# A change to a kernel

A Trainium2 kernel in raw Bass. Each change is traced through the code before it is run; then its result is given, and at the end why.

## The inputs

From the reference program:

~~~python
kernel_name = 'mk_perceiver_d2_seqx_r4_c86b9d'
~~~

The reference program's inputs, by name, type and shape:

~~~text
x: float32 [32, 64, 256]
ctx_768: float32 [32, 256, 192]
mask_BxS2_bk0: bool [32, 256]
L0_xattn_W_q: float32 [256, 512]
L0_xattn_W_k: float32 [192, 512]
L0_xattn_W_v: float32 [192, 512]
L0_xattn_W_o: float32 [512, 256]
L0_xattn_b_o: float32 [256]
L0_attn_wq: float32 [256, 256]
L0_attn_wk_a: float32 [64, 256]
L0_attn_wk_b: float32 [256, 64]
L0_attn_wv_a: float32 [64, 256]
L0_attn_wv_b: float32 [256, 64]
L0_attn_wo: float32 [256, 256]
L0_ffn_weight: float32 [256, 256]
L0_ffn_ln_gamma: float32 [256]
L0_ffn_ln_beta: float32 [256]
L1_xattn_Wq: float32 [256, 256]
L1_xattn_bq: float32 [256]
L1_xattn_Wk: float32 [256, 192]
L1_xattn_bk: float32 [256]
L1_xattn_Wv: float32 [256, 192]
L1_xattn_bv: float32 [256]
L1_xattn_Wo: float32 [256, 256]
L1_xattn_bo: float32 [256]
L1_attn_ln_scale: float32 [256]
L1_attn_ln_bias: float32 [256]
L1_attn_W_hidden: float32 [256, 1024]
L1_attn_b_hidden: float32 [1024]
L1_attn_W_qk: float32 [256, 128]
L1_attn_b_qk: float32 [128]
L1_attn_os_weight: float32 [2, 128]
L1_attn_os_bias: float32 [2, 128]
L1_attn_W_out: float32 [512, 256]
L1_attn_b_out: float32 [256]
L1_ffn_router_w: float32 [160, 256]
L1_ffn_expert_bias: float32 [160]
L1_ffn_w_gate: float32 [160, 128, 256]
L1_ffn_w_down: float32 [160, 256, 128]
L1_ffn_w_gate_shared: float32 [128, 256]
L1_ffn_w_down_shared: float32 [256, 128]
~~~

## The kernel

This version passes the check below. Parts that the changes do not touch are left out, as marked.

~~~python
from contextlib import ExitStack
from math import sqrt
import numpy as np
import concourse.bass as bass
from concourse import mybir
F32 = mybir.dt.float32
I32 = mybir.dt.int32
U32 = mybir.dt.uint32
U8 = mybir.dt.uint8
ALU = mybir.AluOpType
ACT = mybir.ActivationFunctionType
AX = mybir.AxisListType
P = 128
BATCHES, SEQ, DIM = 32, 64, 256
CTX, CDIM = 256, 192
TILES = BATCHES * SEQ // P
H0, D0 = 8, 64
H1, D1 = 16, 16
TOKENS = BATCHES * SEQ
EXPERTS, TOPK, INTER = 160, 8, 128
BLOCKS = -(-((TOKENS * TOPK + EXPERTS * (P - 1)) // P) // 4) * 4
ROWS = BLOCKS * P
PAIRS = TOKENS * TOPK
PAGES = (PAIRS + EXPERTS * (P - 1)) // P
EARLY = 8
PAGE_BITS = 16
WIDE = 272
NEG = -3.4028234663852886e38
class Chain:
    def __init__(self, nc, ctx, eng, name):
        self.eng, self.sem, self.n = eng, ctx.enter_context(nc.semaphore(name)), 0
    def link(self, ins):
        self.n += 1
        ins.then_inc(self.sem, 1)
        self.eng.wait_ge(self.sem, self.n)
    def reset(self):
        if self.n:
            self.eng.sem_clear(self.sem)
        self.n = 0
# ... lines 40 to 53 left out
def bc(ap, axis, n):
    shape = list(ap.shape)
    shape[axis] = n
    return ap.broadcast_to(shape)
def phase2_weights(a, sb):
    loads = []
    def const(dst, src):
        loads.append((dst, src))
    def weights(name, rows, cols, p=P):
        w = sb(name, [p, rows // p, cols])
        const(w[:, :, :], a[name].rearrange("(c p) n -> p c n", p=p))
        return w
    def spread(name, n):
        w = sb(name, [P, n])
        const(w[:, :], bc(a[name].rearrange("(a n) -> a n", a=1), 0, P))
        return w
    def column(name, n):
        w = sb(name, [P, n])
        const(w[:, :], a[name])
        return w
    wf = weights("wf", DIM, DIM)
    wqd, wod = weights("wqd", DIM, DIM), weights("wod", DIM, DIM)
    wka, wkb = weights("wka2", P, DIM), weights("wkb2", P, DIM)
# ... lines 77 to 97 left out
    def __init__(self, nc, sem, name, plan):
        self.name, self.plan = name, plan
        self.sem = {e: sem(f"{name}_{e}") for e in ("pe", "dve", "act", "pool")}
        self.per, self.at = plan.get(name, ({e: 0 for e in self.sem}, {}))
        self.n, self.seen = {}, {}
    def done(self, i, e, ins, event):
        n = self.n.setdefault(i, {k: 0 for k in self.sem})
        n[e] += 1
        assert self.at.get(event, (e, n[e])) == (e, n[e]) and not any(v[e] for k, v in self.n.items() if k > i), (self.name, event, i)
        self.seen[event] = (e, n[e])
        self.plan[self.name] = (n, self.seen)
        ins.then_inc(self.sem[e], 1)
    def wait(self, eng, events, i):
        if i >= 0:
            e, k = max(self.at.get(event, ("pe", 1)) for event in ([events] if isinstance(events, str) else events))
            eng.wait_ge(self.sem[e], i * self.per[e] + k)
def weave(parts):
    due = []
    for start, part in parts:
        due.append([start + next(part), len(due), start, part])
    while due:
        due.sort()
        first = due[0]
        at = next(first[3], None)
        if at is None:
            due.remove(first)
        else:
            first[0] = max(first[0], first[2] + at)
def later_keys(nc, a, G, D, bank, cT, kT, vv, weights, s_ctx):
    pe, act, sp = nc.tensor, nc.scalar, nc.sync
    wka, wkb, wva, wvb, bkd = weights
    def keys_values(i, banks_free=None):
        z = i % 2
        yield -6.24
        G.wait(sp, "v3", i - 2)
        sp.dma_start(cT[z][:, :, :], a["ctx2"][i]).then_inc(s_ctx[z], 16)
        yield 8.64
        pe.wait_ge(s_ctx[z], (i // 2 + 1) * 16)
        if i == 0:
            banks_free()
        for m in range(2):
            D.wait(pe, f"e{4 + m}", i - 1)
            pe.matmul(bank[m][:, :], wka[:, 0, m * P:(m + 1) * P], cT[z][:, 0, :], start=True, stop=False)
        yield 13.06
        for m in range(2):
            r = slice(64 * m, 64 * m + 64)
            G.done(i, "pe", pe.matmul(bank[m][:, :], wkb[r, 0, m * P:(m + 1) * P], cT[z][r, 1, :], start=False, stop=True), f"k{m}")
        for m in range(2):
            yield (1.78, 15.72)[m]
            G.wait(act, f"k{m}", i)
            D.wait(act, "s1", i - 2)
            G.done(i, "act", act.activation(kT[z][:, m, :], bank[m][:, :], ACT.Identity, bias=bkd[:, m:m + 1]), f"k{m}e")
        yield -239.21
        for m in range(2):
            D.wait(pe, f"e{6 + m}", i - 1)
        for t in range(2):
            yield (-151.75, 20.80)[t]
            cols = slice(t * DIM, (t + 1) * DIM)
            for m in range(2):
                q = 2 * m + t
                pe.matmul(bank[2 + m][:, cols], cT[z][:, 0, q * P:(q + 1) * P], wva[:, 0, :], start=True, stop=False)
            for m in range(2):
                q, r = 2 * m + t, slice(64 * m, 64 * m + 64)
                G.done(i, "pe", pe.matmul(bank[2 + m][:, cols], cT[z][r, 1, q * P:(q + 1) * P], wvb[r, 0, :], start=False, stop=True), f"v{q}")
        for m in range(2):
            yield (21.90, -289.55)[m]
            G.wait(act, f"v{2 * m + 1}", i)
            D.wait(act, "pv", i - 2)
            G.done(i, "act", act.copy(vv[z][:, 2 * m:2 * m + 2, :], bank[2 + m][:, :].rearrange("p (c n) -> p c n", c=2)), f"v{m}e")
    return keys_values
def phase2(nc, a, turns, keys_values, routes, rings, sem, bank, X, XN, ident, small, dchain, pool_waits, resident, kT, vv, qs, qb, bg2, sc):
# ... lines 169 to 172 left out
    with ph:
        def sb(name, shape, dt=F32):
            return ph.enter_context(nc.sbuf_tensor(name, shape, dt))
        def pair(name, shape, dt=F32):
            return [sb(f"{name}{z}", shape, dt) for z in range(2)]
# ... lines 178 to 213 left out
        before = pair("before", [P, EXPERTS])
# ... lines 215 to 237 left out
        pe.wait_ge(s_max, 2)
        pe.matmul(bank[7][:, 0:1], ones[0:1, 0, :], sc[0:1, 3:4], start=True, stop=True).then_inc(s_max, 1)
        dve.wait_ge(s_max, 3)
        link(dve.tensor_copy(sc[:, 2:3], bank[7][:, 0:1]))
# ... lines 242 to 250 left out
        C, D, E, F, R, G = turns
        V, W, Y = (Count(nc, sem, n) for n in ("common_turn", "common_up", "common_down"))
        def halves(b):
            return b[:, 0:2 * P].rearrange("p (c n) -> p c n", c=2)
        def mean_var(S, i, st, x, name, scale=1.0, shift=1e-5):
            link(dve.bn_stats(st[:, 0:6], x))
            link(dve.bn_aggr(st[:, 6:8], st[:, 0:6]))
            S.done(i, "dve", dve.tensor_scalar(st[:, 8:9], st[:, 7:8], scale, shift, ALU.mult, ALU.add), name)
        def power(st):
            return pool.tensor_tensor(st[:, 9:10], st[:, 8:9], small[:, 0:1], ALU.pow)
# ... lines 261 to 564 left out
        def grow(j):
            R.wait(pool, "spot", j)
            R.wait(pool, "ids", j - 1)
            pool.tensor_scalar(grown[:, 0, :], need[:, :], float(P), None, ALU.mult)
            step(pool.tensor_tensor(grown[:, 1, :], need[:, :], fresh[:, 1, :], ALU.mult))
            pool.tensor_tensor(room[:, :], room[:, :], grown[:, 0, :], ALU.add)
            pool.tensor_tensor(lift[:, :], lift[:, :], grown[:, 0, :], ALU.add)
            R.done(j, "pool", pool.tensor_tensor(origin[:, :], origin[:, :], grown[:, 1, :], ALU.add), "grown")
        def stage_f(j):
# ... lines 574 to 643 left out
            for k in range(TOPK):
                yield (47.60, -147.38, -265.62, -402.66, -929.45, -425.55, -194.73, -197.20)[k]
                R.wait(pool, "ids", j)
                pool.indirect_dma_start(out=xs_d, out_offset=bass.IndirectOffsetOnAxis(ap=slot_id[z][:, k:k + 1], axis=0),
                                        in_=xw[z][:, k, :], in_offset=None, bounds_check=last_row, oob_is_err=False).then_inc(s_rows[z], 16)
            if j == TILES - 1:
                grow(j)
        def first_weights():
            yield -20.90
            sp.wait_ge(s_rows[0], 16 * TOPK)
            with nc.allow_non_contiguous_dma(reason="one word of each page"):
                sp.dma_start(todo_row[0:1, 0:EARLY], page_words(xs_d)[0:1, 0:EARLY, :].rearrange("p q o -> p (q o)")).then_inc(s_todo, 16)
            sp.wait_ge(s_todo, 16)
            D.wait(sp, "pv", TILES - 1)
            for r in range(EARLY):
                load_weights(sp, a, todo_row, r, w[r], s_w[r])
        def common_in():
            for n in range(TILES // 2):
                yield 1.60 * n
                if n == 0:
                    D.wait(sp, [f"pT{u}" for u in range(8)], TILES - 1)
                V.wait(sp, "pe", n - 3)
                for z in range(2):
                    sp.wait_ge(s_xf[z], (n + 1) * 16)
                sp.dma_start(ex[:, 5 + n % 3, :].rearrange("p (g n) -> p g n", g=2), xf_d.rearrange("(q g p) n -> q p g n", g=2, p=P)[n]).then_inc(s_common[n % 3], 16)
# ... lines 669 to 682 left out
        def common_up():
            for n in range(TILES // 2):
                yield 2.20 * n
                V.wait(pe, "act", n)
                W.wait(pe, "act", n - 2)
                for c in range(2):
                    last = pe.matmul(bank[2 + n % 2][:, 0:DIM], wgs[:, c, :], ex[:, n % 2, c * DIM:(c + 1) * DIM], start=(c == 0), stop=(c == 1))
                W.done("pe", last)
                W.wait(act, "pe", n)
                Y.wait(act, "pe", n - 2)
                W.done("act", act.activation(ex[:, 4, n % 2 * DIM:n % 2 * DIM + DIM], bank[2 + n % 2][:, 0:DIM], ACT.Silu))
        def common_down():
            for n in range(TILES // 2):
                yield 2.20 * n
                if n == 0:
                    D.wait(pe, "norm", TILES - 1)
                    E.wait(pe, ("x4", "x5"), TILES - 1)
                W.wait(pe, "act", n)
                Y.wait(pe, "dve", n - 3)
                for z in range(2):
                    at = n % 2 * DIM + z * P
                    last = pe.matmul(bank[4 + n % 3][:, z * DIM:(z + 1) * DIM], ex[:, 4, at:at + P], wds[:, 0, :], start=True, stop=True)
                Y.done("pe", last)
        def common_out():
            for n in range(TILES // 2):
                yield 2.20 * n
                Y.wait(dve, "pe", n)
                Y.done("dve", dve.tensor_tensor(X[:, 2 * n:2 * n + 2, :], bank[4 + n % 3][:, :].rearrange("p (g n) -> p g n", g=2), X[:, 2 * n:2 * n + 2, :], ALU.add))
# ... lines 711 to 722 left out
    def __init__(self, nc, sem, name):
        self.sem = {e: sem(f"{name}_{e}") for e in ("pe", "dve", "act")}
    def done(self, e, ins):
        ins.then_inc(self.sem[e], 1)
    def wait(self, eng, e, b):
        if b >= 0:
            eng.wait_ge(self.sem[e], b + 1)
def page_words(xs_d):
    return xs_d.rearrange("(q p) w -> p q w", p=P)[:, :, DIM + 1:DIM + 2]
def load_weights(sp, a, todo_row, q, dst, s_w):
    e = sp.value_load(todo_row[0:1, q:q + 1].bitcast(U32))
    sp.dma_start(dst, a["wexp"][bass.ds(e, 1)].rearrange("a p n -> (a p) n"), bounds_check="skip_entire_dma").then_inc(s_w, 16)
def experts(nc, a, sem, bank, ident, todo_row, xs_d, y_d, X, tops, rates, spots, wts, spare, rings, dchain, out):
    pe, dve, act, pool, sp = nc.tensor, nc.vector, nc.scalar, nc.gpsimd, nc.sync
    DEEP = 8
    UP, DOWN, AHEAD, STRIDE, WEIGHED = 2, 4, 6, 87, 12
    DOUBLES = 16
    ex, pT, xw, slot_id, w, xgT, h, s_rows, s_todo, s_w = rings
    ph = ExitStack()
    with ph:
        xg = ph.enter_context(nc.sbuf_tensor("xg", [P, DOUBLES, 2, WIDE], F32))
        y = ph.enter_context(nc.sbuf_tensor("y", [P, DEEP, DIM], F32))
        zw = ph.enter_context(nc.sbuf_tensor("zw", [P, TILES, TOPK], F32))
        total = ph.enter_context(nc.sbuf_tensor("total", [P, 4, TILES], F32))
        junk = ph.enter_context(nc.sbuf_tensor("junk", [P, 2, EXPERTS], F32))
# ... lines 748 to 753 left out
        T, U, D = (Count(nc, sem, n) for n in ("turn", "up", "down"))
# ... lines 755 to 759 left out
        def load(b):
            z = b % DEEP
            D.wait(sp, "pe", b - DEEP)
            load_weights(sp, a, todo_row, 2 * steps[b // 2] + b % 2, w[z], s_w[z])
        def load_rows(d):
            gone = d - DOUBLES
            if gone >= 0:
                T.wait(act, "pe", 2 * gone + 1)
                b = 2 * gone + 1
                act.wait_ge(s_y[b % DEEP], (b // DEEP + 1) * 16)
            act.dma_start(xg[:, d % DOUBLES, :, :], doubles[steps[d]]).then_inc(s_g[d % DOUBLES], 16)
        def turn(b):
            z, bk = b % DEEP, bank[b % 4]
            d = b // 2
            pe.wait_ge(s_g[d % DOUBLES], (d // DOUBLES + 1) * 16)
            T.wait(pe, "dve", b - 4)
            for c in range(2):
                last = pe.transpose(bk[:, c * P:(c + 1) * P], xg[:, d % DOUBLES, b % 2, c * P:(c + 1) * P], ident[:, :])
            T.done("pe", last)
            T.wait(dve, "pe", b)
            U.wait(dve, "pe", b - DEEP)
            T.done("dve", dve.tensor_copy(xgT[z][:, :, :], bk[:, 0:2 * P].rearrange("p (c n) -> p c n", c=2)))
        def up(b):
            z, bk = b % DEEP, bank[4 + b % 2]
            pe.wait_ge(s_w[z], (b // DEEP + 1) * 16)
            T.wait(pe, "dve", b)
            U.wait(pe, "act", b - 2)
            for c in range(2):
                last = pe.matmul(bk[:, 0:P], w[z][:, c * P:(c + 1) * P], xgT[z][:, c, :], start=(c == 0), stop=(c == 1))
            U.done("pe", last)
            U.wait(act, "pe", b)
            D.wait(act, "pe", b - DEEP)
            U.done("act", act.activation(h[z][:, :], bk[:, 0:P], ACT.Silu))
        def down(b):
# ... lines 794 to 803 left out
            pool.indirect_dma_start(out=y_d, out_offset=bass.IndirectOffsetOnAxis(ap=who, axis=0), in_=y[:, z, :],
                                    in_offset=None, bounds_check=last_pair, oob_is_err=False).then_inc(s_y[z], 16)
        def weigh(b):
            t, k = divmod(b, WEIGHED)
# ... lines 808 to 824 left out
        def spread(n):
            if n == 0:
                act.wait_ge(s_wts, 1)
            t, k = diags[n // TOPK], n % TOPK
            act.activation(diag[n], ident[:, :], ACT.Copy, scale=wts[:, t, k:k + 1]).then_inc(s_diag, 1)
# ... lines 830 to 853 left out
        RING = len(g)
# ... lines 855 to 875 left out
        for t in diags:
# ... lines 877 to 881 left out
            for k in range(TOPK):
                last = pe.matmul(bk[:, 0:DIM], diag[n * TOPK + k], g[t % RING][:, k, :], start=False, stop=(k == TOPK - 1))
            last.then_inc(s_mix, 1)
        pairs = [t for t in range(TILES) if sums[t] == "d"]
        for i in range(0, len(pairs), 2):
            for k in range(TOPK):
                for z in range(2):
                    t = pairs[i + z]
                    if k == 0:
# ... lines 891 to 893 left out
                        prev = X[:, t, :]
                    else:
                        dve.wait_ge(s_sum[z], i // 2 * TOPK + k)
                        prev = y[:, 2 * ((i + z) % 4) + (k - 1) % 2, :]
# ... lines 898 to 900 left out
        for t in range(TILES):
            n = place[t]
            if sums[t] == "p":
                act.wait_ge(s_mix, n + 1)
                act.copy(X[:, t, :], bank[n % 4][:, 0:DIM]).then_inc(s_copy, 1)
                act.wait_ge(s_copy, n + 1)
                act.dma_start(outs[t], X[:, t, :]).then_inc(s_out, 16)
            else:
                act.wait_ge(s_sum[n % 2], (n // 2 + 1) * TOPK)
                act.dma_start(outs[t], y[:, 2 * (n % 4) + (TOPK - 1) % 2, :]).then_inc(s_o[n % 4], 16)
# ... lines 911 to 913 left out
def phase1_weights(a, sb):
    groups = {"k": [], "q": [], "m": [], "v": [], "o": []}
    def load(group, name, shape, dst, src):
        buf = sb(name, shape)
        groups[group].append((dst(buf), src))
        return buf
    whole = lambda w: w[:, :]
    wka = load("k", "wk0a", [P, 512], whole, a["wk0a"])
    wkb = load("k", "wk0b", [P, 512], whole, a["wk0b"])
    wq = load("q", "wq0", [P, 2, 512], lambda w: w[:, :, :], a["wq0"].rearrange("(c p) n -> p c n", p=P))
    bo = load("m", "bo0", [P, DIM], whole, bc(a["bo0"].rearrange("(a n) -> a n", a=1), 0, P))
# ... lines 925 to 932 left out
    groups["o"].append((wraw[:, 0:2, :], a["wqs"].rearrange("(c p) n -> p c n", p=P)))
    groups["o"].append((wraw[0:64, 2, :], a["wkb"]))
    wlb = load("o", "wlb", [P, DIM], lambda w: w[64:128, :], a["wvb"])
    wla = load("o", "wla", [P, 2, P], lambda w: w[:, :, 0:64], a["wka"].rearrange("(c p) n -> p c n", p=P))
    groups["o"].append((wla[:, :, 64:128], a["wva"].rearrange("(c p) n -> p c n", p=P)))
    wos = load("o", "wos", [P, 2, DIM], lambda w: w[:, :, :], a["wos"].rearrange("(c p) n -> p c n", p=P))
    gam = load("o", "gam", [P, DIM], whole, bc(a["gam"].rearrange("(a n) -> a n", a=1), 0, P))
    bet = load("o", "bet", [P, DIM], whole, bc(a["bet"].rearrange("(a n) -> a n", a=1), 0, P))
    rope = load("o", "rope", [P, 2 * P], whole, bc(a["c_rope"], 0, P))
    return (wka, wkb, wq, bo, mk, wva, wvb, wo, wraw, wlb, wla, wos, gam, bet, rope, pTB), groups
def phase1(nc, a, plan, keys_values, sem, bank, X, XN, ident, head, small, dchain, resident, loads, prepared, sc, amaxes, xs_d):
    pe, dve, act, pool, sp = nc.tensor, nc.vector, nc.scalar, nc.gpsimd, nc.sync
    ph = ExitStack()
    with ph:
        def sb(name, shape, dt=F32):
            return ph.enter_context(nc.sbuf_tensor(name, shape, dt))
        def pair(name, shape, dt=F32):
            return [sb(f"{name}{z}", shape, dt) for z in range(2)]
        (wka, wkb, wq, bo, mk, wva, wvb, wo, wraw, wlb, wla, wos, gam, bet, rope, pTB), groups = phase1_weights(a, sb)
        tern, wf, wod = resident[0], resident[1], resident[3]
        bqd, bvd, bod, bg, bqk, cones = (resident[k] for k in (8, 10, 11, 16, 18, 28))
# ... lines 954 to 956 left out
        idle = sb("idle", [1, 2])
        cT = pair("cT1", [P, 2, 512])
        kT, cN = pair("kTA", [P, 4, 512]), pair("cNA", [P, 4, CDIM])
        stA = sb("stA", [P, 16])
        xnA = sb("xnA", [P, DIM])
# ... lines 962 to 967 left out
        pT = sb("pTA", [P, 4, 2, 2, P])
        low, high = pair("mixlow", [P, 2, 256]), pair("mixhigh", [P, 4, 2, 64])
        oT = sb("oTA", [P, 4, P])
        x1 = pair("x1", [P, DIM])
# ... lines 972 to 983 left out
        oTB = sb("oTB", [P, 2, P])
        t3 = sb("t3", [P, 2, DIM])
        s_setup, s_id, s_clear, s_load = sem("s_setup"), sem("s_id"), sem("s_clear"), sem("s_load")
        s_first, s_others = sem("s_first_x"), sem("s_other_x")
# ... lines 988 to 994 left out
        def fetch(queue, group):
            for dst, src in groups[group]:
                queue.dma_start(dst, src).then_inc(s_group[group], 16)
        def fetched(eng, group):
            eng.wait_ge(s_group[group], 16 * len(groups[group]))
# ... lines 1000 to 1007 left out
        for p in range(2):
            pool.memset(high[p][:, :, :, :], 0.0).then_inc(s_setup, 1)
        pool.memset(zeros[:, 0:DIM], 0.0).then_inc(s_setup, 1)
        pool.memset(zeros[:, DIM:DIM + 1].bitcast(U32), PAIRS).then_inc(s_setup, 1)
        pool.memset(zeros[:, DIM + 1:WIDE].bitcast(U32), EXPERTS).then_inc(s_setup, 1)
        for e in (dve, act, pool):
            e.wait_ge(s_setup, 7)
        K, Q, A, B = (Turns(nc, sem, n, plan) for n in ("K", "Q", "A", "B"))
        def mean_var(S, i, st, x, name, scale=1.0, shift=1e-5):
            link(dve.bn_stats(st[:, 0:6], x))
            link(dve.bn_aggr(st[:, 6:8], st[:, 0:6]))
            S.done(i, "dve", dve.tensor_scalar(st[:, 8:9], st[:, 7:8], scale, shift, ALU.mult, ALU.add), name)
        def power(st):
            return pool.tensor_tensor(st[:, 9:10], st[:, 8:9], small[:, 0:1], ALU.pow)
        def keys(i):
            z = i % 2
            yield -287.91
            K.wait(sp, "k3", i - 2)
            sp.dma_start(cT[z][:, :, :], a["ctx2"][i]).then_inc(s_ctx[z], 16)
            A.wait(sp, ("low0", "low1"), i - 2)
            sp.dma_start(cN[z][:, :, :], a["ctxn"][i]).then_inc(s_nat[z], 16)
            if i == 0:
                fetch(sp, "v")
                fetch(sp, "o")
                sp.dma_start(X[:, 1:TILES, :], xs[:, 1:TILES, :]).then_inc(s_others, 16)
            if i == 1:
                for dst, src in loads:
                    sp.dma_start(dst, src).then_inc(s_load, 16)
            for p in range(2):
                yield (8.91, -208.03)[p]
                if p == 0:
                    if i == 0:
                        fetched(pe, "k")
                    pe.wait_ge(s_ctx[z], (i // 2 + 1) * 16)
                for m in (2 * p, 2 * p + 1):
                    A.wait(pe, f"{('low', 'high')[m % 2]}{p}e", i - 1)
                    pe.matmul(bank[m][:, :], wka[:, m * P:(m + 1) * P], cT[z][:, 0, :], start=True, stop=False)
            for p in range(2):
                yield (15.24, -17.35)[p]
                for m in (2 * p, 2 * p + 1):
                    r = slice(64 * (m % 2), 64 * (m % 2) + 64)
                    K.done(i, "pe", pe.matmul(bank[m][:, :], wkb[r, m * P:(m + 1) * P], cT[z][r, 1, :], start=False, stop=True), f"k{m}")
        def keys_out(i):
            z = i % 2
            for m in range(4):
                yield (17.12, -13.34, 20.53, -44.59)[m]
                K.wait(act, f"k{m}", i)
                A.wait(act, "s1", i - 2)
                K.done(i, "act", act.copy(kT[z][:, m, :], bank[m][:, :]), f"k{m}e")
        def queries(i):
            z = i % 2
            yield 9.89
            if i == 0:
                dve.wait_ge(s_first, 16)
                pool.wait_ge(s_first, 16)
            if i == 1:
                dve.wait_ge(s_others, 16)
                pool.wait_ge(s_others, 16)
            mean_var(Q, i, stA, X[:, i, :], "var")
            yield -641.07
            Q.wait(pool, "var", i)
            Q.done(i, "pool", power(stA), "rstd")
            yield -113.64
            Q.wait(dve, "rstd", i)
            Q.wait(dve, "xnT", i - 1)
            Q.done(i, "dve", dve.tensor_scalar(xnA[:, :], X[:, i, :], stA[:, 6:7], stA[:, 9:10], ALU.subtract, ALU.mult), "xn")
            yield -560.85
            if i == 0:
                fetched(pool, "m")
                fetched(dve, "m")
            A.wait(pool, "x1", i - 2)
            Q.done(i, "pool", pool.tensor_tensor(xb[z][:, :], X[:, i, :], bo[:, :], ALU.add), "xb")
            dve.tensor_scalar(mb[:, :], mk[:, i, :], 1.0, -NEG, ALU.subtract, ALU.mult)
            yield -52.07
            Q.wait(pe, "xn", i)
            A.wait(pe, "pT2e", i - 1)
            if i == 0:
                pe.wait_ge(s_id, 16)
            for c in range(2):
                last = pe.transpose(bank[4][:, c * P:(c + 1) * P], xnA[:, c * P:(c + 1) * P], ident[:, :])
            Q.done(i, "pe", last, "xnT")
            yield 13.62
            Q.wait(act, "xnT", i)
            Q.wait(act, "q", i - 1)
            Q.done(i, "act", act.copy(xT[:, :, :], bank[4][:, 0:2 * P].rearrange("p (c n) -> p c n", c=2)), "xT")
            yield -43.15
            if i == 0:
                fetched(pe, "q")
            Q.wait(pe, "xT", i)
            for m in range(4):
                for c in range(2):
                    last = pe.matmul(bank[4][:, m * P:(m + 1) * P], wq[:, c, m * P:(m + 1) * P], xT[:, c, :], start=(c == 0), stop=(c == 1))
            Q.done(i, "pe", last, "q")
            yield 3.78
            Q.wait(act, "q", i)
            A.wait(act, "s1", i - 1)
            Q.done(i, "act", act.copy(qT[:, :, :], bank[4][:, :].rearrange("p (m n) -> p m n", m=4)), "qT")
        def unit(i, j):
            yield (24.05, 25.92, 26.68, 31.27)[j]
# ... lines 1107 to 1126 left out
            yield (27.28, 30.19, 32.08, 33.98)[j]
            A.wait(pool, f"rec{j}", i)
            A.done(i, "pool", pool.tensor_tensor(sm[:, j, :, :], sm[:, j, :, :], bc(rec[:, 2 * j:2 * j + 2].rearrange("p (n o) -> p n o", o=1), 2, 256),
                                                 ALU.mult), f"nrm{j}")
            yield (27.58, 30.49, 32.38, 34.28)[j]
            A.wait(pe, f"nrm{j}", i)
            if j == 0:
                Q.wait(pe, "qT", i)
            elif j == 1:
                A.wait(pe, "x1", i - 1)
            else:
                A.wait(pe, f"pT{j - 2}e", i)
            for n in range(2):
                for c in range(2):
                    at = (2 * n + c) * P
                    last = pe.transpose(bank[4 + j % 2][:, at:at + P], sm[:, j, n, c * P:(c + 1) * P], ident[:, :])
            A.done(i, "pe", last, f"pT{j}")
            yield (-259.75, -51.49, -143.84, -189.52)[j]
            eng, en, copy = ((dve, "dve", dve.tensor_copy), (act, "act", act.copy))[j % 2]
            A.wait(eng, f"pT{j}", i)
            A.wait(eng, ("low0", "low1")[j // 2], i - 1)
            A.done(i, en, copy(pT[:, j, :, :, :].rearrange("p n c q -> p (n c q)"), bank[4 + j % 2][:, :]), f"pT{j}e")
        def attend(i):
            z = i % 2
            for p in range(2):
                yield (18.38, 20.41)[p]
                Q.wait(pe, "qT", i)
                for m in (2 * p, 2 * p + 1):
                    K.wait(pe, f"k{m}e", i)
                for n in range(2):
                    m = 2 * p + n
                    for b in range(2):
                        for g in range(2):
                            rows = slice(64 * g, 64 * g + 64)
                            last = pe.matmul(bank[2 * p + g][64 * b:64 * b + 64, 256 * n:256 * n + 256], qT[rows, m, 64 * b:64 * b + 64],
                                             kT[z][rows, m, 256 * b:256 * b + 256], start=True, stop=True)
                A.done(i, "pe", last, f"s{p}")
        def blend(i, p):
            z = i % 2
            yield (38.10, 41.03)[p]
            for j in (2 * p, 2 * p + 1):
                A.wait(pe, f"pT{j}e", i)
            pe.wait_ge(s_nat[z], (i // 2 + 1) * 16)
            rows = pT[:, 2 * p:2 * p + 2, :, :, :].rearrange("p j n c q -> p (j n) c q")
            for b in range(2):
                for c in range(2):
                    pe.matmul(bank[2 * p][:, 256 * b:256 * b + 256].rearrange("p (h q) -> p h q", h=4), cN[z][:, 2 * b + c, 0:P],
                              rows[:, :, c, 64 * b:64 * b + 64], start=(c == 0), stop=(c == 1))
            for c in range(2):
                for b in range(2):
                    last = pe.matmul(bank[2 * p + 1][64 * b:64 * b + 64, 0:256].rearrange("p (h q) -> p h q", h=4), cN[z][:, 2 * b + c, P:CDIM],
                                     rows[:, :, c, 64 * b:64 * b + 64], start=(c == 0), stop=(c == 1))
            A.done(i, "pe", last, f"low{p}")
            yield (39.30, 42.10)[p]
            A.wait(act, f"low{p}", i)
            A.wait(act, f"head{p}", i - 1)
            A.done(i, "act", act.copy(low[p][:, :, :], bank[2 * p][:, :].rearrange("p (b n) -> p b n", b=2)), f"low{p}e")
            yield (39.30, 42.10)[p]
            A.wait(dve, f"low{p}", i)
            A.wait(dve, f"head{p}", i - 1)
            for b in range(2):
                r = slice(64 * b, 64 * b + 64)
                last = dve.tensor_copy(high[p][r, :, b, :], bank[2 * p + 1][r, 0:256].rearrange("p (h q) -> p h q", h=4))
            A.done(i, "dve", last, f"high{p}e")
            yield (40.60, 43.40)[p]
            if i == 0:
                fetched(pe, "v")
            A.wait(pe, f"low{p}e", i)
            A.wait(pe, f"high{p}e", i)
            A.wait(pe, "pT3e", i)
            for n in range(2):
                for c in range(2):
                    for g in range(2):
                        k, m = 2 * g + n, 2 * p + n
                        cols = slice(D0 * (2 * m + g), D0 * (2 * m + g) + D0)
                        dst = bank[5][64 * g:64 * g + 64, m * P:(m + 1) * P].rearrange("p (b q) -> p b q", b=2)
                        last = pe.matmul(dst, (wva, wvb)[c][:, cols], low[p][:, :, 64 * k:64 * k + 64] if c == 0 else high[p][:, k, :, :],
                                         start=(c == 0), stop=(c == 1))
            A.done(i, "pe", last, f"head{p}")
        def gather(i):
            z = i % 2
            yield 45.00
            A.wait(act, ("head0", "head1"), i)
            A.wait(act, "yp", i - 1)
            A.done(i, "act", act.copy(oT[:, :, :], bank[5][:, :].rearrange("p (m n) -> p m n", m=4)), "oTe")
            yield -21.24
            if i == 0:
                fetched(pe, "o")
            A.wait(pe, "oTe", i)
            for m in range(4):
# ... lines 1217 to 1222 left out
        def latent(i):
# ... lines 1224 to 1242 left out
            B.wait(act, "qk", i - 1)
            B.done(i, "act", act.copy(xTB[:, :, :], bank[6][:, 0:2 * P].rearrange("p (c n) -> p c n", c=2)), "xT")
            yield -244.51
            B.wait(pe, "xT", i)
# ... lines 1247 to 1259 left out
            B.wait(act, "v", i - 1)
            B.done(i, "act", act.copy(lat[:, :], bank[7][:, 0:P]), "late")
            yield -150.07
            B.wait(pe, "late", i)
            for m in range(2):
                last = pe.matmul(bank[6][:, 256 + m * P:256 + (m + 1) * P], wlb[0:64, m * P:(m + 1) * P], lat[0:64, :], start=True, stop=True)
            B.done(i, "pe", last, "qk")
            wv = wlb[64:128, :].rearrange("p (u h d) -> p h u d", u=8, h=2)
            for b in range(2):
                for h in range(2):
                    last = pe.matmul(bank[7][64 * h:64 * h + 64, b * P:(b + 1) * P].rearrange("p (u d) -> p u d", u=8), lat[64:128, 64 * b:64 * b + 64],
                                     wv[:, h, :, :], start=True, stop=True)
            B.done(i, "pe", last, "v")
            yield 34.65
# ... lines 1274 to 1291 left out
        def half(i, f):
            yield (38.72, 39.32)[f]
            for c in (2 * f, 2 * f + 1):
# ... lines 1295 to 1298 left out
                for m in range(2):
                    for b in range(2):
                        at = 256 * f + P * m
                        last = pe.matmul(bank[6 + c % 2][64 * b:64 * b + 64, at:at + P], qTB[rows, m, 64 * b:64 * b + 64],
                                         kx[rows, m, b, :, :].rearrange("p h n -> p (h n)"), start=True, stop=True)
                B.done(i, "pe", last, f"s{c}")
            for c in (2 * f, 2 * f + 1):
                yield (-348.73, -70.43, 32.36, -233.36)[c]
                src = bank[6 + c % 2][:, 256 * f:256 * f + 256].rearrange("p (h n) -> p h n", h=4)
                B.wait(dve, f"s{c}", i)
                link(dve.tensor_reduce(negm[:, c, :], src, AX.X, ALU.max, negate=True))
                B.wait(dve, f"pT{f}", i - 1)
                B.done(i, "dve", dve.tensor_tensor(pB[:, c, :].rearrange("p (h n) -> p h n", h=4), src,
# ... lines 1312 to 1329 left out
            B.wait(act, "pv", i - 1)
            B.done(i, "act", act.copy(pTB[:, 4 * f:4 * f + 4, :], bank[6 + f][:, :].rearrange("p (n q) -> p n q", n=4)), f"pT{f}e")
        def project(i):
            z = i % 2
# ... lines 1334 to 1345 left out
            for m in range(2):
                for b in range(2):
                    for c in range(4):
                        u, n = 4 * m + c, 4 * (c // 2) + 2 * (c % 2) + m
                        last = pe.matmul(bank[6][32 * c:32 * c + 32, P * m + 64 * b:P * m + 64 * b + 64], vx[:, b, u, :],
                                         pTB[:, n, 64 * b:64 * b + 64], start=True, stop=True)
            B.done(i, "pe", last, "pv")
            B.wait(pe, "recx", i)
# ... lines 1354 to 1358 left out
            B.wait(act, "ot", i - 1)
            B.done(i, "act", act.copy(recT[:, :], bank[7][:, 0:DIM]), "recTe")
            yield -156.31
            B.wait(dve, "pv", i)
# ... lines 1363 to 1379 left out
            yield -272.43
            link(dve.scalar_tensor_tensor(out=t3[:, 0, :], in0=X[:, i, :], scalar=stB[:, 6:7], in1=gam[:, :], op0=ALU.subtract, op1=ALU.mult))
            yield -263.40
            B.wait(dve, "rstd3", i)
            link(dve.scalar_tensor_tensor(out=XN[:, i, :], in0=t3[:, 0, :], scalar=stB[:, 9:10], in1=bet[:, :], op0=ALU.mult, op1=ALU.add))
            B.done(i, "dve", dve.tensor_reduce(amaxes[:, i:i + 1], XN[:, i, :], AX.X, ALU.max, apply_absolute_value=True), "xn3")
        def clearing():
            for i in range(TILES):
                yield 28.0 * i
                if i == 0:
                    act.wait_ge(s_setup, 7)
                act.dma_start(spaces[i], bc(zeros[:, :].rearrange("p (q m) -> p q m", q=1), 1, BLOCKS // TILES)).then_inc(s_clear, 16)
        def rotate():
            yield -19.74
            fetched(dve, "o")
            cos, sin = rope[:, 0:P], rope[:, P:2 * P]
            for dst, src, np_ in ((wqs[:, 0, :], wraw[:, 0, :], P), (wqs[:, 1, :], wraw[:, 1, :], P), (wlb[0:64, :], wraw[0:64, 2, :], 64)):
                yield 114.24
                s4 = src.rearrange("p (n t) -> p t n", t=2)
                d4 = dst.rearrange("p (n t) -> p t n", t=2)
                tmp, tmp2 = t3[0:np_, 0, 0:P], t3[0:np_, 0, P:2 * P]
                dve.tensor_tensor(tmp, s4[:, 1, :], sin[0:np_], ALU.mult)
                link(dve.tensor_tensor(tmp2, s4[:, 0, :], cos[0:np_], ALU.mult))
                dve.tensor_tensor(d4[:, 0, :], tmp2, tmp, ALU.subtract)
                tmp, tmp2 = t3[0:np_, 1, 0:P], t3[0:np_, 1, P:2 * P]
                dve.tensor_tensor(tmp, s4[:, 0, :], sin[0:np_], ALU.mult)
                link(dve.tensor_tensor(tmp2, s4[:, 1, :], cos[0:np_], ALU.mult))
                link(dve.tensor_tensor(d4[:, 1, :], tmp2, tmp, ALU.add))
            dve.memset(idle[:, 1:2], 0.0).then_inc(s_rot, 1)
        def prepare():
            yield -7.07
            for e in (dve, pe):
                e.wait_ge(s_load, 16 * len(loads))
            dve.tensor_reduce(sc[:, 0:1], wf[:, :, :], AX.XY, ALU.add, apply_absolute_value=True).then_inc(s_prep, 1)
            dve.tensor_scalar(bqd[:, :], bqd[:, :], 0.25, None, ALU.mult).then_inc(s_prep, 1)
            dve.tensor_scalar(bqk[:, :], bqk[:, :], 0.5, None, ALU.mult)
            dve.tensor_scalar(qs[:, :], head[:, :], 0.25, None, ALU.mult)
            dve.tensor_scalar(bg2[:, :], bg[:, :], 0.5, None, ALU.mult)
            for c in range(2):
                last = dve.tensor_scalar(both[:, c, :], cones[:, 0, :], bvd[:, c:c + 1], None, ALU.mult)
            last.then_inc(s_prep, 1)
            yield -383.52
            B.wait(pe, "x2", 0)
            pe.wait_ge(s_prep, 3)
            pe.matmul(bank[7][:, 256:257], cones[:, 0, :], sc[:, 0:1], start=True, stop=True)
            for c in range(2):
                last = pe.matmul(bank[7][:, 0:DIM], both[:, c, :], wod[:, c, :], start=(c == 0), stop=(c == 1))
            last.then_inc(s_prep, 1)
            yield -5.73
            dve.wait_ge(s_prep, 4)
            link(dve.tensor_scalar(sc[:, 1:2], bank[7][:, 256:257], 1.0 / (DIM * DIM), None, ALU.mult))
            dve.tensor_tensor(bod[:, :], bank[7][:, 0:DIM], bod[:, :], ALU.add).then_inc(s_prep, 1)
            yield -489.28
            link(dve.tensor_scalar(sc[:, 5:6], sc[:, 1:2], 1e-5, None, ALU.add))
            link(dve.reciprocal(sc[:, 6:7], sc[:, 5:6]))
            for m in range(2):
                dve.tensor_scalar(qb[:, m, :], head[:, :], bqd[:, m:m + 1], None, ALU.mult)
            yield -0.43
            link(dve.tensor_scalar(wtmp[:, :, :], wf[:, :, :], sc[:, 6:7], None, ALU.mult))
            link(dve.tensor_scalar(tern[:, :, :], wtmp[:, :, :], 0.5, None, ALU.is_gt))
            yield -244.21
            link(dve.tensor_scalar(wtmp[:, :, :], wtmp[:, :, :], -0.5, None, ALU.is_lt))
            link(dve.tensor_tensor(tern[:, :, :], tern[:, :, :], wtmp[:, :, :], ALU.subtract))
        def banks_free():
            for q in range(4):
                A.wait(pe, f"{('low', 'high')[q % 2]}{q // 2}e", TILES - 1)
        period = 33.66
        parts = [(564.85, keys_values(0, banks_free)), (40.00, clearing()), (-96.69, rotate()), (85.08, prepare())]
        for i in range(TILES):
            at = i * period
            parts += [(at, keys(i)), (at, keys_out(i)), (at, queries(i)), (at, attend(i)), (at, gather(i)), (at, blend(i, 0)), (at, blend(i, 1)), (at + 25.40, latent(i)), (at + 25.40, project(i))]
            parts += [(at, unit(i, j)) for j in range(4)] + [(at + 25.70, half(i, f)) for f in range(2)]
        weave(parts)
        B.wait(dve, "xn3", TILES - 1)
        dve.tensor_reduce(sc[:, 7:8], amaxes[:, :], AX.X, ALU.max).then_inc(s_prep, 1)
        pe.wait_ge(s_prep, 6)
        sp.wait_ge(s_clear, 16 * TILES)
        dchain.reset()
    nc.all_engine_barrier()
def program(nc, a, out, plan):
    ctx = ExitStack()
    with ctx:
        dve, pool = nc.vector, nc.gpsimd
        def sb(name, shape, dt=F32):
            return ctx.enter_context(nc.sbuf_tensor(name, shape, dt))
        bank = [ctx.enter_context(nc.psum_tensor(f"bank{k}", [P, 512], F32)) for k in range(8)]
        def sem(name):
            return ctx.enter_context(nc.semaphore(name))
        X = sb("X", [P, TILES, DIM])
        XN = sb("XN", [P, TILES, DIM])
        amaxes = sb("amaxes", [P, TILES])
        ident = sb("ident", [P, P])
        head = sb("head", [P, 2])
# ... lines 1473 to 1477 left out
        xs_d = nc.dram_tensor("xs_d", (ROWS, WIDE), F32, kind="Internal").ap()
        xf_d = nc.dram_tensor("xf_d", (TOKENS, DIM), F32, kind="Internal").ap()
        y_d = nc.dram_tensor("y_d", (PAIRS, DIM), F32, kind="Internal").ap()
# ... lines 1481 to 1483 left out
        turns = [Turns(nc, sem, n, plan) for n in "CDEFRG"]
        cT, kT, vv = [sb("cT20", [P, 2, 512])], [sb("kTC0", [P, 2, 512])], [sb("vvC0", [P, 4, DIM])]
        keys_values = later_keys(nc, a, turns[5], turns[1], bank, cT, kT, vv, resident[4:8] + resident[9:10], [sem(f"s_ctx2{z}") for z in range(2)])
        phase1(nc, a, plan, keys_values, sem, bank, X, XN, ident, head, small, dchain, resident, loads, prepared, sc, amaxes, xs_d)
        cT.append(sb("cT21", [P, 2, 512]))
        kT.append(sb("kTC1", [P, 2, 512]))
        vv.append(sb("vvC1", [P, 4, DIM]))
        tops, spots = sb("tops", [P, TILES, TOPK]), sb("spots", [P, TILES, EXPERTS])
# ... lines 1492 to 1499 left out
        phase2(nc, a, turns, keys_values, (tops, rates, spots, todo_row, xs_d, xf_d), rings, sem, bank, X, XN, ident, small, dchain, pool_waits, resident,
               kT, vv, *prepared[0:3], sc)
        spare = [buf.rearrange("p m n -> p (m n)") for buf in (cT[0][:, :, :], cT[1][:, :, :], kT[0][:, :, :], kT[1][:, :, :], vv[0][:, :, :], vv[1][:, :, :])]
        experts(nc, a, sem, bank, ident, todo_row, xs_d, y_d, X, tops, rates, spots, wts, spare, rings, dchain, out)
def lay_out(i):
    c = np.ascontiguousarray
    t = lambda k: c(np.asarray(i[k]).T)
    keys = np.asarray(i["ctx_768"]).reshape(TILES, 512, CDIM).transpose(0, 2, 1)
    d = {
        "x": np.asarray(i["x"]).reshape(TILES, P, DIM),
        "ctx2": c(np.stack([keys[:, 0:P], np.concatenate([keys[:, P:], keys[:, P:]], axis=1)], axis=2)),
        "ctxn": c(np.asarray(i["ctx_768"]).reshape(TILES, 4, P, CDIM).transpose(0, 2, 1, 3)),
        "mask": np.asarray(i["mask_BxS2_bk0"]).reshape(TILES, 512),
        "wq0": np.asarray(i["L0_xattn_W_q"]),
        "wo0": np.asarray(i["L0_xattn_W_o"]), "bo0": np.asarray(i["L0_xattn_b_o"]),
        "wqs": t("L0_attn_wq"), "wka": t("L0_attn_wk_a"), "wkb": t("L0_attn_wk_b"), "wva": t("L0_attn_wv_a"),
        "wvb": t("L0_attn_wv_b"), "wos": t("L0_attn_wo"),
        "gam": np.asarray(i["L0_ffn_ln_gamma"]), "bet": np.asarray(i["L0_ffn_ln_beta"]),
# ... lines 1518 to 1540 left out
def kernel(**inputs):
    import concourse.bacc as bacc
    from concourse.bass_utils import run_bass_kernel_spmd
    arrays = lay_out(inputs)
    plan = {}
    for _ in range(2):
        nc = bacc.Bacc("TRN2", target_bir_lowering=False, num_devices=1)
        a = {n: nc.dram_tensor(f"in_{n}", v.shape, mybir.dt.from_np(v.dtype), kind="ExternalInput").ap() for n, v in arrays.items()}
        out = nc.dram_tensor("out", (TOKENS, DIM), F32, kind="ExternalOutput").ap()
        program(nc, a, out, plan)
    r = run_bass_kernel_spmd(nc, [{f"in_{n}": v for n, v in arrays.items()}], core_ids=[0])
    return r.results[0]["out"].reshape(BATCHES, SEQ, DIM)
~~~

## The check

Each version is built for the chip and then run in the instruction-level simulator with its race detector on. The run must end, and the outputs must be finite and agree with the reference within bounds. A version can fail by a data race, a semaphore race, a deadlock, NaN or inf, wrong values, a read of memory that it has not written, or a refusal by the build. The simulator fills memory that was never written with NaN and refuses most reads of bytes that still belong to an earlier tile. The race detector takes semaphore waits and drains, with what follows from them, as order. Queue order serves between TensorE's matmuls and transposes, except in the row-tile case below; on another engine it does not order a compute instruction's write after an earlier compute instruction's read, whatever the distance. It also counts as data races, when nothing orders them, two engines on one PSUM bank and 32-partition quadrant, reads included; two matmuls from different row tiles of one tiling mode into one bank and quadrant; and two Pool instructions in which different Q7 cores both read or both write the same 16 partitions, the cores being counted from each operand's start partition. A wait on an engine's compute instruction covers its earlier compute instructions. Most reads of SBUF or PSUM bytes last written under another tensor's name are refused, padding included.

## Change 1, to the kernel above

~~~diff
--- before.py
+++ after.py
@@ -1040,20 +1040,23 @@
                         fetched(pe, "k")
                     pe.wait_ge(s_ctx[z], (i // 2 + 1) * 16)
                 for m in (2 * p, 2 * p + 1):
-                    A.wait(pe, f"{('low', 'high')[m % 2]}{p}e", i - 1)
-                    pe.matmul(bank[m][:, :], wka[:, m * P:(m + 1) * P], cT[z][:, 0, :], start=True, stop=False)
+                    if p == 0:
+                        A.wait(pe, f"t{m}", i - 1)
+                    else:
+                        K.wait(pe, f"k{m - 2}e", i)
+                    pe.matmul(bank[m % 2][:, :], wka[:, m * P:(m + 1) * P], cT[z][:, 0, :], start=True, stop=False)
             for p in range(2):
                 yield (15.24, -17.35)[p]
                 for m in (2 * p, 2 * p + 1):
                     r = slice(64 * (m % 2), 64 * (m % 2) + 64)
-                    K.done(i, "pe", pe.matmul(bank[m][:, :], wkb[r, m * P:(m + 1) * P], cT[z][r, 1, :], start=False, stop=True), f"k{m}")
+                    K.done(i, "pe", pe.matmul(bank[m % 2][:, :], wkb[r, m * P:(m + 1) * P], cT[z][r, 1, :], start=False, stop=True), f"k{m}")
         def keys_out(i):
             z = i % 2
             for m in range(4):
                 yield (17.12, -13.34, 20.53, -44.59)[m]
                 K.wait(act, f"k{m}", i)
                 A.wait(act, "s1", i - 2)
-                K.done(i, "act", act.copy(kT[z][:, m, :], bank[m][:, :]), f"k{m}e")
+                K.done(i, "act", act.copy(kT[z][:, m, :], bank[m % 2][:, :]), f"k{m}e")
         def queries(i):
             z = i % 2
             yield 9.89
@@ -1151,8 +1154,12 @@
             for p in range(2):
                 yield (18.38, 20.41)[p]
                 Q.wait(pe, "qT", i)
-                for m in (2 * p, 2 * p + 1):
-                    K.wait(pe, f"k{m}e", i)
+                if p == 0:
+                    for m in range(4):
+                        K.wait(pe, f"k{m}e", i)
+                else:
+                    A.wait(pe, "low1e", i - 1)
+                    A.wait(pe, "high1e", i - 1)
                 for n in range(2):
                     m = 2 * p + n
                     for b in range(2):
@@ -1166,27 +1173,32 @@
             yield (38.10, 41.03)[p]
             for j in (2 * p, 2 * p + 1):
                 A.wait(pe, f"pT{j}e", i)
+            if p == 0:
+                A.wait(pe, ("t2", "t3"), i)
+            else:
+                A.wait(pe, "low0e", i)
+                A.wait(pe, "high0e", i)
             pe.wait_ge(s_nat[z], (i // 2 + 1) * 16)
             rows = pT[:, 2 * p:2 * p + 2, :, :, :].rearrange("p j n c q -> p (j n) c q")
             for b in range(2):
                 for c in range(2):
-                    pe.matmul(bank[2 * p][:, 256 * b:256 * b + 256].rearrange("p (h q) -> p h q", h=4), cN[z][:, 2 * b + c, 0:P],
+                    pe.matmul(bank[2][:, 256 * b:256 * b + 256].rearrange("p (h q) -> p h q", h=4), cN[z][:, 2 * b + c, 0:P],
                               rows[:, :, c, 64 * b:64 * b + 64], start=(c == 0), stop=(c == 1))
             for c in range(2):
                 for b in range(2):
-                    last = pe.matmul(bank[2 * p + 1][64 * b:64 * b + 64, 0:256].rearrange("p (h q) -> p h q", h=4), cN[z][:, 2 * b + c, P:CDIM],
+                    last = pe.matmul(bank[3][64 * b:64 * b + 64, 256 * p:256 * p + 256].rearrange("p (h q) -> p h q", h=4), cN[z][:, 2 * b + c, P:CDIM],
                                      rows[:, :, c, 64 * b:64 * b + 64], start=(c == 0), stop=(c == 1))
             A.done(i, "pe", last, f"low{p}")
             yield (39.30, 42.10)[p]
             A.wait(act, f"low{p}", i)
             A.wait(act, f"head{p}", i - 1)
-            A.done(i, "act", act.copy(low[p][:, :, :], bank[2 * p][:, :].rearrange("p (b n) -> p b n", b=2)), f"low{p}e")
+            A.done(i, "act", act.copy(low[p][:, :, :], bank[2][:, :].rearrange("p (b n) -> p b n", b=2)), f"low{p}e")
             yield (39.30, 42.10)[p]
             A.wait(dve, f"low{p}", i)
             A.wait(dve, f"head{p}", i - 1)
             for b in range(2):
                 r = slice(64 * b, 64 * b + 64)
-                last = dve.tensor_copy(high[p][r, :, b, :], bank[2 * p + 1][r, 0:256].rearrange("p (h q) -> p h q", h=4))
+                last = dve.tensor_copy(high[p][r, :, b, :], bank[3][r, 256 * p:256 * p + 256].rearrange("p (h q) -> p h q", h=4))
             A.done(i, "dve", last, f"high{p}e")
             yield (40.60, 43.40)[p]
             if i == 0:
@@ -1441,8 +1453,9 @@
             link(dve.tensor_scalar(wtmp[:, :, :], wtmp[:, :, :], -0.5, None, ALU.is_lt))
             link(dve.tensor_tensor(tern[:, :, :], tern[:, :, :], wtmp[:, :, :], ALU.subtract))
         def banks_free():
-            for q in range(4):
-                A.wait(pe, f"{('low', 'high')[q % 2]}{q // 2}e", TILES - 1)
+            A.wait(pe, ("t0", "t1"), TILES - 1)
+            A.wait(pe, ("low1e", "low0e"), TILES - 1)
+            A.wait(pe, "high1e", TILES - 1)
         period = 33.66
         parts = [(564.85, keys_values(0, banks_free)), (40.00, clearing()), (-96.69, rotate()), (85.08, prepare())]
         for i in range(TILES):
~~~

### Trace

1. The diff, hunk by hunk.
   - `keys`, first loop: `A.wait(low/high …e, i - 1)` becomes `A.wait(pe, f"t{m}", i - 1)` for p == 0 and `K.wait(pe, f"k{m - 2}e", i)` for p == 1. The destination `bank[m]` becomes `bank[m % 2]`.
   - `keys`, second loop: the closing matmul goes to `bank[m % 2]`.
   - `keys_out`: the copy reads `bank[m % 2]`.
   - `attend`: p == 0 waits k0e to k3e. p == 1 waits low1e and high1e of i - 1. Score banks stay at `2 * p + g`.
   - `blend`, waits and matmuls: new waits on (t2, t3) or on low0e and high0e. Low goes to bank 2, and high to bank 3 at columns 256p.
   - `blend`, copies: they read bank 2 and the 256p half of bank 3.
   - `banks_free`: waits on (t0, t1), (low1e, low0e) and high1e of the last tile.
   - No buffer, semaphore or shape is added.

2. How a wait resolves. `wait` takes `self.at.get(event, ("pe", 1))` and waits for `i * per[e] + k`. The first build records the plan and the second uses it. For K, PE has four dones per i (k0..k3) and ACT has four (k0e..k3e). So in the second build `k0` is ("pe", 1), `k0e` is ("act", 1) and `k1e` is ("act", 2). With i = 0, `K.wait(pe, "k0e", 0)` means K_act >= 1. With i - 1 = -1, the `if i >= 0` test drops the wait.

3. Order of emission inside `keys(0)`. `weave` resumes one generator at a time, and a yield value only sets when it resumes, through `max(first[0], first[2] + at)`. It cannot swap two parts of one generator. The first loop resumes at 8.91 for p = 0, then at max(8.91, -208.03) = 8.91 for p = 1. The second loop resumes at 15.24 for p = 0, then at max(15.24, -17.35) = 15.24 for p = 1. All of its TensorE instructions therefore enter the PE stream in this order:
   - p = 0: s_ctx and group "k" waits, then `matmul(bank[0], wka…, start=True, stop=False)` and the same into bank 1. Neither carries an increment.
   - p = 1: wait K_act >= 1, wka matmul m = 2 into bank 0; wait K_act >= 2, wka matmul m = 3 into bank 1.
   - Second loop: wkb matmul m = 0 with the done "k0", then k1, k2, k3.

4. Question: who raises K_act to 1 before the PE passes p = 1? The only printed ACT done on K is in `keys_out`: `K.done(i, "act", act.copy(kT[z][:, m, :], bank[m % 2][:, :]), f"k{m}e")`. Just before it stands `K.wait(act, f"k{m}", i)`, which for m = 0, i = 0 is K_pe >= 1. The first K_pe increment is on the wkb matmul for m = 0, which is in the second loop, behind the p = 1 wait in the same PE stream.

5. Can the PE reach that matmul anyway? The wait is an instruction of the PE's own stream (`eng.wait_ge`) placed before it. The Trainium skill's page on TensorE lets the engine pull only LDWEIGHTS ahead of matmuls in flight; MATMULs start and complete in program order. So k0 is not executed while the wait stands. The cycle is:
   - PE waits K_act >= 1;
   - ACT waits K_pe >= 1;
   - the increment of K_pe sits after the PE's wait.
   
   No other engine increments K_act in the printed lines. An early K_act done elsewhere would also move the recorded index of k0e, and the assertion in `done` ties each event to its index. The cycle closes on the first tile.

6. Could semaphore leftovers or the plan soften this wait? In the first build the default is ("pe", 1) with per = 0, but that build is not run. Only the second `nc` is passed to `run_bass_kernel_spmd`. There, `plan["K"]` holds the real indices, since `keys_out(0)` emitted "k0e" in build one. The emission order is the same in both builds because the start and yield values are unchanged, so the asserts hold and the wait is K_act >= 1.

7. A middle trip for comparison. For i = 5 the p = 1 wait would be K_act >= 21, and k0 of tile 5 is PE done 21, again emitted afterwards. The defect does not depend on i. Even apart from the waits, the wka matmul for m = 2 would be issued to bank 0 with start=True between the two halves of the m = 0 group. That would destroy the partial sum, but it is never reached.

8. Remaining hunks, `t{j}`. Those dones must lie in `unit`, whose lines 1107 to 1126 are left out, so neither their existence nor their engine can be checked. If they are absent, the default ("pe", 1) would make weak waits. For i = 0 in `keys` the wait is skipped, so nothing there comes before the stall.

9. `attend`. Scores p = 0 into banks 0 and 1 follow k0e..k3e, the key readers of those banks. Scores p = 1 into banks 2 and 3 need the previous tile's low1e (ACT, bank 2) and high1e (DVE, bank 3), and both are waited for. The two waits are separate, so the tuple `max` does not drop an engine. This place is sound.

10. `blend`. For p = 1, low overwrites bank 2 after low0e, and high writes bank 3 columns 256:512 after high0e. The copies read the same 256p halves, each of 256 fp32, inside the 2 KiB bank. Matmul and copy column counts agree. The p = 0 case rests on t2 and t3, which are unseen.

11. `banks_free`. low1e and low0e are both ACT events, so the tuple resolves to the later one. high1e is waited for by itself. Banks 2 and 3 are covered. Banks 0 and 1 rest on t0 and t1.

12. Build and earlier failures. Every operand keeps its size and engine and only bank indices change, so nothing printed invites a refusal. Before the PE stalls in `keys(0)`, it has written only banks 0 and 1 among those that changed use. The one changed reader of these, the ACT copy, is itself blocked, so no race on them comes first.

13. Weighing. The circular wait between `K.wait(pe, f"k{m - 2}e", i)` and the later "k0" done is certain on every schedule and is met on the first tile. The weak-wait possibility at `t{j}` is unseen and lies later. The version is expected to hang with the PE at K_act >= 1 and ACT at K_pe >= 1.

Verdict before the run: it deadlocks (chance of passing: 2 in 100).

### Result

The version deadlocked.

~~~text
DeadlockException: Deadlock detected!
simulate(): machine quiescent with 42 timeline(s) still parked — deadlock:
  core 0 I-117: parked on SemWait { wait: SyncWait { sync_type: semaphore, id: 145, ant_name: Some("K_pe"), wait_mode: sem_ge_imm, wait_value: Some(4), wait_reg: None }, receive_overhead_ns: 0 }
  core 0 I-150: parked on SemWait { wait: SyncWait { sync_type: semaphore, id: 147, ant_name: Some("K_act"), wait_mode: sem_ge_imm, wait_value: Some(1), wait_reg: None }, receive_overhead_ns: 29 }
  core 0 I-173: parked on SemWait { wait: SyncWait { sync_type: semaphore, id: 149, ant_name: Some("Q_pe"), wait_mode: sem_ge_imm, wait_value: Some(1), wait_reg: None }, receive_overhead_ns: 8 }
[cut]
~~~

## Trying a fix

Steps 4 and 5 found it: `K_act` >= 1 (I-150) is the p = 1 wait before the k0 done. `K_pe` >= 4 (I-117) fits sp's k3 wait; `Q_pe` >= 1 (I-173) is query work behind the stall. Each key pair must finish and be copied first. The list is cut.

~~~diff
--- before.py
+++ after.py
@@ -1035,5 +1035,5 @@
                     sp.dma_start(dst, src).then_inc(s_load, 16)
             for p in range(2):
-                yield (8.91, -208.03)[p]
+                yield (8.91, 17.13)[p]
                 if p == 0:
                     if i == 0:
@@ -1046,5 +1046,4 @@
                         K.wait(pe, f"k{m - 2}e", i)
                     pe.matmul(bank[m % 2][:, :], wka[:, m * P:(m + 1) * P], cT[z][:, 0, :], start=True, stop=False)
-            for p in range(2):
                 yield (15.24, -17.35)[p]
                 for m in (2 * p, 2 * p + 1):
@@ -1054,5 +1053,5 @@
             z = i % 2
             for m in range(4):
-                yield (17.12, -13.34, 20.53, -44.59)[m]
+                yield (17.12, -13.34, 17.14, -44.59)[m]
                 K.wait(act, f"k{m}", i)
                 A.wait(act, "s1", i - 2)
~~~

The merged loop closes k0 and k1 before banks 0 and 1 are reused. Offsets 17.12, 17.13 and 17.14 emit first copies, second matmuls and second copies in that order, all before `attend` at 18.38 waits for k3e. Thus these waits follow their producers, and no partial sum is cleared. The remaining risk is in the left-out lines of `unit`: t0 to t3 may not mark the last score read, or may lie on different engines. Chance of passing: 83 in 100.

The patched version passed the check.

The run confirms that the merged loop with the two new offsets, 17.13 and 17.14, removes the deadlock (17.12 was there before); the patched version was not run on a chip. The patch cures the fault and adds no wait. It moves "k2" and "k3" from 15.24 to 17.13, and their copies from 20.53 to 17.14, which puts those copies ahead of ACT work placed between. No run tested the merge without the offsets, so neither part is proven alone.

## Why change 1 failed

The deciding rule comes from the code: a wait holds back everything later in its own engine's stream, so the work that leads to its increment must not stand behind it. Before the change each of the four key groups had its own bank, and the p = 1 waits named events of the previous tile, so both passes could stand ahead of the closing matmuls.

The Trainium skill's guide to hangs lists unsatisfiable waits as a cause, so a chip would hang too (not run).

The trace in hindsight. The forecast was right. Steps 3 to 5 decided it.

Step 13, "ACT at K_pe >= 1", is false for the first parking place: ACT meets `Q.wait(act, "xnT", i)` at 13.62, before `keys_out` at 17.12. Step 10, "The copies read the same 256p halves, each of 256 fp32", is false for low: it reads `bank[2][:, :]`, 512 columns; only high reads 256p. Step 12, "only bank indices change", is also too narrow: the high matmuls and copies move from columns 0:256 to 256p:256p+256.

Step 7's second fault, wka m = 2 between the two halves of the m = 0 group, is absent from the patched version, which closes that group first. Steps 8, 10 and 11 left `t{j}` open on omitted lines of `unit`; the deadlock does not test them, but the patched version keeps those waits and passes the check.

To carry over. When a PSUM bank is reused within one tile behind a new wait on its evacuation, check that the matmul which lets the evacuation start is emitted before that wait in the same stream. Check also that the evacuating engine has no earlier wait on work behind it.
